# A change to a kernel

A Trainium2 kernel in Tile. Each change is traced through the code before it is run; then its result is given, and at the end why.

## The inputs

From the reference program:

~~~python
kernel_name = 'mk_cond_seq_d1_seqx_r2_a43de0'
~~~

The reference program's inputs, by name, type and shape:

~~~text
x: float32 [16, 512, 512]
cond_1024: float32 [16, 512]
mask_BxSxSx11_ik0: int32 [16, 512, 512, 11]
L0_cond_W_self: float32 [512, 1024]
L0_cond_b_self: float32 [512]
L0_cond_w_bias: float32 [11]
L0_cond_b_bias: float32 []
L0_cond_Wq: float32 [2, 512, 512]
L0_cond_bq: float32 [2, 512]
L0_cond_Wk: float32 [2, 512, 512]
L0_cond_bk: float32 [2, 512]
L0_cond_Wout: float32 [2, 16, 32, 512]
L0_cond_bout: float32 [2, 512]
~~~

## The kernel

This version passes the check below. Parts that the changes do not touch are left out, as marked.

~~~python
from contextlib import ExitStack
import concourse.bass as bass
import concourse.tile as tile
from concourse import mybir
from concourse._compat import with_exitstack
F32 = mybir.dt.float32
I32 = mybir.dt.int32
AF = mybir.ActivationFunctionType
ALU = mybir.AluOpType
AX = mybir.AxisListType
P = 128
NEG = -9000000000000000.0
@with_exitstack
def gat_kernel(
    ctx: ExitStack,
    tc: tile.TileContext,
    xT,
    xn,
    xkvT,
    qT,
    adj,
    wsT,
# ... lines 23 to 33 left out
):
    nc = tc.nc
    B, F, N = xT.shape
    NG, L = adj.shape[3], adj.shape[4]
    H, DH = 16, 32
    C = F // P
    HL = P // DH
    NT = N // P
    BM = B * NG
    S = 2 * NG
    W = H * S
    ND = NG - 1
    WD = H * 2 * ND
    R = P // HL
    HN = (N - NG) // 2
    SCALE = float(1.0 / DH**0.5)
    PSUM = bass.MemoryType.PSUM
    DRAM = bass.MemoryType.DRAM
    const = ctx.enter_context(tc.tile_pool(name="const", bufs=1))
    dram = ctx.enter_context(tc.tile_pool(name="dram", bufs=1, space=DRAM))
    late = ctx.enter_context(tc.tile_pool(name="late", bufs=1))
    load = ctx.enter_context(tc.tile_pool(name="load", bufs=2))
    sfp = ctx.enter_context(tc.tile_pool(name="sfp", bufs=3))
    msk = ctx.enter_context(tc.tile_pool(name="msk", bufs=2))
    ps_s = ctx.enter_context(tc.tile_pool(name="ps_s", bufs=2, space=PSUM))
    acc = {}
    def bank(name):
        return acc["pool"].tile([P, 512], F32, tag="acc", name=name)
    ctx.enter_context(tc.manual_schedule())
    ws_v = const.tile([P, C, F], F32, name="ws_v")
    ws_s = const.tile([P, 4, 2, F // 2], F32, name="ws_s")
    qw = const.tile([P, C, B], F32, name="qw")
    qwD = const.tile([P, 2, B], F32, name="qwD")
    wb_sb = const.tile([P, L], F32, name="wb_sb")
    bb_sb = const.tile([P, 1], F32, name="bb_sb")
    kvn = const.tile([P, C, BM], F32, name="kvn")
    g0 = const.tile([P, C, WD], F32, tag="g", name="g0")
    zero = const.tile([P, HL * 2 * DH], F32, name="zero")
    cq_d = dram.tile([B, H, 2, NG], F32, name="cq_d")
    EARLY = 5
    parts_of = ((0, EARLY), (EARLY, B))
    vw_d = [dram.tile([2, C, (hi - lo) * NG, P], F32, name=f"vw_d{lo}") for lo, hi in parts_of]
    bd_d = [dram.tile([C, hi - lo, 32, HL, 2, DH], F32, name=f"bd_d{lo}") for lo, hi in parts_of]
    g_d = dram.tile([C * C, P, B - 2, WD // C], F32, name="g_d")
    g1_d = dram.tile([C * C, P, WD // C], F32, name="g1_d")
    nz_d = dram.tile([B, N], F32, name="nz_d")
    xs, xns, rss, adjs, nzs, sfs, cqs, gs, vds = {}, {}, {}, {}, {}, {}, {}, {}, {}
    adds, fulls, wts, outs, held, conds, prods = {}, {}, {}, [], [None] * 3, {}, {}
    sums, parts, done, cleared = {}, {}, {}, []
    ksums, fsums, terms, weighs, smalls, cqD, nzD, outsum, outt, whole = [{} for _ in range(10)]
    def behind(one, other):
        if other is not None:
            info = mybir.DependencyInfo(mybir.DependencyClass.Sync, mybir.DependencyReason.DATA)
            tc.add_manual_dep(one.ins, other.ins.name, info, reason="loads in turn")
    def load_x(b, ks=range(C), ins=None):
        if ks[0] == 0:
            if b % 4 == 3:
                t = late.tile([P, B, HL, 2, ND], F32, tag="st", name=f"x{b}").rearrange("p b h d m -> p (b h d m)")
                xs[b] = t[:, : C * N].rearrange("p (c n) -> p c n", c=C)
            else:
                xs[b] = load.tile([P, C, N], F32, tag=f"x{b % 4}", name=f"x{b}", bufs=1)
        at = slice(ks[0], ks[-1] + 1)
        behind(nc.sync.dma_start(xs[b][:, at], xT[b].rearrange("(c p) n -> p c n", p=P)[:, at]), ins)
    def load_xn(b, h, ins=None, js=slice(0, 2)):
        if js.start == 0:
            xns[b, h] = load.tile([P, 2, F], F32, tag="xn", name=f"xn{b}_{h}")
        rows = xn[b].rearrange("(p h j) f -> p h j f", h=2, j=2)[:, h]
        behind(nc.sync.dma_start(xns[b, h][:, js], rows[:, js]), ins)
    def load_adj(b, h, ins=None, ts=slice(0, 2)):
        if ts.start == 0:
            adjs[b, h] = load.tile([P, 2, S * L], I32, tag="adj", name=f"adj{b}_{h}", bufs=3)
        a = adj[b, h * 2 * P : (h + 1) * 2 * P].rearrange("(t p) d m l -> p t (d m l)", p=P)
        behind(nc.sync.dma_start(adjs[b, h][:, ts], a[:, ts]), ins)
    def load_cq(b, ins=None):
        cqs[b] = load.tile([P, 2, HL, S], F32, tag="cq", name=f"cq{b}")
        for p in range(2):
            behind(nc.sync.dma_start(
                cqs[b][bass.ts(p, P // 2)].rearrange("p c h m -> p (c h m)"),
                cq_d[b : b + 1, bass.ts(p, H // 2)].rearrange("b h d m -> b (h d m)").partition_broadcast(P // 2),
            ), ins if p == 0 else None)
    def load_keys(b, ks=range(C), ins=None):
        if ks[0] == 0:
            gs[b] = (gp if b % 2 else const).tile([P, C, WD], F32, tag="g", name=f"g{b}", bufs=1)
        src = g1_d if b == 1 else g_d[:, :, b - 2]
        at = slice(C * ks[0], C * (ks[-1] + 1))
        to = gs[b].rearrange("p c (a w) -> p (c a) w", a=C)[:, at]
        behind(nc.sync.dma_start(to, src.rearrange("x p w -> p x w")[:, at]), ins)
    def load_values(b, ins=None, home=None):
        pool, tag = home or (gp, "vd")
        vds[b] = pool.tile([P, 2, HL, 2, DH], F32, tag=tag, name=f"vd{b}", bufs=1)
        for a in range(HL):
            of = bd_d[b >= EARLY][a // 2 * 2 : a // 2 * 2 + 2, b if b < EARLY else b - EARLY]
            behind(nc.sync.dma_start(
                vds[b][bass.ts(a, R)].rearrange("p c e i g -> p c (e i g)"), of.rearrange("c r e i g -> r c (e i g)")
            ), ins if a == 0 else None)
    def clear_first():
        n = C * EARLY * 32 // P
        nc.gpsimd.dma_start(
            bd_d[0].rearrange("c b r e i g -> (c b r) (e i g)").rearrange("(n p) w -> p n w", p=P),
            zero.unsqueeze(1).to_broadcast([P, n, HL * 2 * DH]),
        )
    def clear_rest(n, ins):
        rows = (B - EARLY) * 8
        to = bd_d[1][n // 2].rearrange("b r e i g -> (b r) (e i g)").rearrange("(n p) w -> p n w", p=rows)
        behind(nc.sync.dma_start(
            to[:, n % 2 * 2 : n % 2 * 2 + 2], zero[:rows].unsqueeze(1).to_broadcast([rows, 2, HL * 2 * DH])
        ), ins)
    def blocks(n):
# ... lines 142 to 144 left out
        for e in range(HL):
            for i in range(2):
                j = (e * S) // 32 + i
                for d in range(2):
                    lo = max(e * S + d * NG, 32 * j)
                    hi = min(e * S + (d + 1) * NG, 32 * j + 32)
                    if lo < hi:
                        m, r = lo - e * S - d * NG, lo - 32 * j
                        found.append((bb[:, r : r + hi - lo, e, i], vv[d, :, m : m + hi - lo, e]))
        return found
    def clears(b):
        at = cleared.count(b)
        cleared.append(b)
        if b < 3 and (b, at) != (0, 0):
            clear_rest(3 * b - 1 + at, done["exp" if at == 1 else "xsum"])
    def spill(n, queue=nc.sync):
        for _ in range(n):
            queue.dma_start(*copies.pop(0))
    def row_sum(b, j):
        if j == 0:
            rss[b] = msk.tile([P, 4], F32, tag="rs", name=f"rs{b}")
        t = xns[b, j // 2]
        nc.scalar.activation(t[:, j % 2], t[:, j % 2], AF.Identity, accum_out=rss[b][:, j : j + 1])
    def row_flag(b):
        t = rss[b, "flag"] = msk.tile([P, 4], F32, tag="nz4", name=f"nz4_{b}")
        nc.gpsimd.tensor_scalar(t, rss[b], 0.0, 0.0, ALU.is_equal, ALU.is_equal)
    def store_nz(b):
        nc.sync.dma_start(nz_d[b].rearrange("(p j) -> p j", j=4), rss.pop((b, "flag")))
    def load_nz(b, ins=None):
        nzs[b] = load.tile([P, N], F32, tag="nz", name=f"nz{b}")
        behind(nc.sync.dma_start(nzs[b], nz_d[b : b + 1].partition_broadcast(P)), ins)
    def row_sums(b):
        t = rss[b] = load.tile([P, 2, F], F32, tag="xn", name=f"rx{b}")[:, 0]
        nc.gpsimd.tensor_add(t, xs[b][:, 0], xs[b][:, 1])
        for k in range(2, C):
            nc.gpsimd.tensor_add(t, t, xs[b][:, k])
    def row_flags(b):
        ps = bank(f"ps_nz{b}")
        for a in range(HL):
            nc.tensor.matmul(ps[bass.ts(a, R), :N], ones[:, :R], rss[b], start=True, stop=True)
        nzs[b] = load.tile([P, N], F32, tag="nz", name=f"nz{b}")
        nc.vector.tensor_scalar(nzs[b], ps[:, :N], 0.0, None, ALU.not_equal)
    def weight_sums():
        (a11, a12), (a21, a22) = [[ws_v[:, 2 * j : 2 * j + 2, bass.ts(i, F // 2)] for j in range(2)] for i in range(2)]
        s1, s2, s3, s4 = (ws_s[:, i] for i in range(4))
        nc.gpsimd.tensor_add(s1, a21, a22)
        nc.gpsimd.tensor_sub(s2, s1, a11)
        nc.gpsimd.tensor_sub(s3, a11, a21)
        nc.gpsimd.tensor_sub(s4, a12, s2)
    def half(l):
        return slice(NG + l * HN, NG + (l + 1) * HN)
    def x_block(b, j, l):
        return xs[b][:, 2 * j : 2 * j + 2, half(l)]
    def x_sum(b, n):
        if b > 0:
            t = xsum.tile([P, 2, HN], F32, tag=f"t{n}", name=f"t{b}_{n}")
        else:
            if n == 1:
                held[0] = sfp.tile([P, C, N], F32, tag="sf", name="t0")
            t = held[0][:, n - 1, : 2 * HN].rearrange("p (k n) -> p k n", k=2)
        sums[b, n] = t
        one, two = {
            1: lambda: (x_block(b, 0, 1), x_block(b, 0, 0)),
            2: lambda: (x_block(b, 1, 1), sums[b, 1]),
            3: lambda: (x_block(b, 1, 1), x_block(b, 0, 1)),
            4: lambda: (x_block(b, 1, 0), sums[b, 2]),
        }[n]()
        done["xsum"] = nc.gpsimd.tensor_sub(t, one, two)
    def product(b, n):
# ... lines 214 to 222 left out
        x = x()
        home = "d" if n == 2 else "c" if n in (3, 5) else "a"
        first, last = n in (1, 2, 5), n in (2, 3, 4)
        if first:
            parts[b, home] = bank(f"ps_{home}{b}")
        for i in range(2):
            for k in range(2):
                for a in range(2):
                    at = i * P + a * P // 2
                    if isinstance(w, tuple):
                        lhs = ws_v[:, 2 * w[1] + k, bass.ds(w[0] * F // 2 + at, P // 2)]
                    else:
                        lhs = ws_s[:, w, k, bass.ds(at, P // 2)]
                    to = parts[b, home][bass.ts(a, P // 2)]
                    nc.tensor.matmul(
# ... lines 238 to 244 left out
    def partial(b, f, l):
        to = block(b, f, l)
        for i in range(2):
            done["partial"] = nc.vector.scalar_tensor_tensor(
                to[:, i], nzs[b][:, half(l)], qw[:, 2 * f + i, b : b + 1], parts[b, "a"][:, bass.ts(i, HN)],
                ALU.mult, ALU.add,
            )
    def block(b, f, l):
        return sfs[b][:, 2 * f : 2 * f + 2, half(l)]
    def joined(b, key, f, l):
        done["joined"] = nc.vector.tensor_add(
            block(b, f, l), parts[b, key][:, : 2 * HN].rearrange("p (i n) -> p i n", i=2), block(b, f, l)
        )
    def new_self(b):
        sfs[b] = sfp.tile([P, C, N], F32, tag="sf", name=f"sf{b}")
        nc.scalar.copy(sfs[b][:, :, :NG], kvn[:, :, bass.ts(b, NG)])
    def mask_mul(b, h, labels=range(11)):
        a = adjs[b, h].rearrange("p t (m l) -> p (t m) l", l=L)
        if labels[0] == 0:
            prods[b, h] = (msk if h == 0 or b == 0 else xsum).tile(
# ... lines 265 to 267 left out
        if b == 0:
            nc.scalar.copy(p[:, :, :L], a)
            nc.gpsimd.tensor_mul(p[:, :, :L], p[:, :, :L], wb_sb.unsqueeze(1).to_broadcast([P, 2 * S, L]))
        else:
            for l in labels:
                nc.scalar.activation(p[:, :, l], a[:, :, l], AF.Identity, scale=wb_sb[:, l : l + 1])
    def mask_count(b, h):
        a = adjs[b, h]
        cond = msk.tile([P, 2 * S], F32, tag="cond", name=f"cond{b}_{h}")
        done["count"] = nc.vector.tensor_reduce(cond, a.rearrange("p t (m l) -> p (t m) l", l=L), AX.X, ALU.add)
        nc.gpsimd.tensor_scalar(prods[b, h][:, :, L], cond, 0.0, NEG, ALU.is_le, ALU.mult)
    def mask_sum(b, h):
        add = conds[b, h] = msk.tile([P, 2 * S], F32, tag="add", name=f"add{b}_{h}")
        done["masks"] = nc.vector.tensor_reduce(add, prods.pop((b, h)), AX.X, ALU.add)
        adds[b, h] = msk.tile([P, HL, S], F32, tag=f"both{h}", name=f"both{b}_{h}")
    def mask_spread(b, h, quarters=range(4)):
        add = conds[b, h]
        for a in quarters:
            p, u = bass.ts(a // 2, P // 2), a % 2
            done["spread"] = nc.scalar.copy(
                adds[b, h][p].rearrange("p (t u) m -> p t u m", u=2)[:, :, u],
                add[bass.ts(u, P // 2)].rearrange("p (t m) -> p t m", t=2),
            )
    def key_block(b, f, c):
        return gs[b].rearrange("p k (q c w) -> p k q c w", q=2, c=2)[:, 2 * f : 2 * f + 2, :, c]
    def feat_block(b, f, l):
        return sfs[b][:, 2 * f : 2 * f + 2, bass.ts(l, N // 2)]
    def key_sum(b, n, engine=nc.gpsimd):
        if (b, n) == (0, 1):
            t = msk.tile([P, H * S], F32, tag="full", name="k0_1")[:, : 4 * WD // HL]
            ksums[b, n] = t.rearrange("p (k q w) -> p k q w", k=2, q=2)
        elif n < 3:
            ksums[b, n] = xsum.tile([P, 2, 2, WD // HL], F32, tag=f"k{n}", name=f"k{b}_{n}")
        to, one, two = {
            1: lambda: (ksums[b, 1], key_block(b, 0, 1), key_block(b, 0, 0)),
            2: lambda: (ksums[b, 2], key_block(b, 1, 1), ksums[b, 1]),
            3: lambda: (key_block(b, 0, 1), key_block(b, 1, 1), key_block(b, 0, 1)),
            4: lambda: (ksums[b, 2], key_block(b, 1, 0), ksums[b, 2]),
        }[n]()
        done["ksum"] = engine.tensor_sub(to, one, two)
    def feat_sum(b, n, engine=nc.gpsimd):
        if n < 4:
            fsums[b, n] = xsum.tile([P, 2, N // 2], F32, tag=f"f{n}", name=f"f{b}_{n}")
        if n == 1:
            engine.tensor_add(fsums[b, 1], feat_block(b, 0, 1), feat_block(b, 1, 1))
            return
        to, one, two = {
            2: lambda: (fsums[b, 2], fsums[b, 1], feat_block(b, 0, 0)),
            3: lambda: (fsums[b, 3], feat_block(b, 0, 0), feat_block(b, 0, 1)),
            4: lambda: (fsums[b, 2], feat_block(b, 1, 0), fsums[b, 2]),
        }[n]()
        done["fsum"] = engine.tensor_sub(to, one, two)
    def pair(name, n):
        return ps_s.tile([P, HL, N // 2], F32, tag=f"s{n % 2}", name=name, bufs=1)
    def wide(t):
        return t[:, :, : HL * S]
    def score_terms(slot, of, keys, ks, first=0, groups=range(4)):
        for g in groups:
            for k in ks:
                for p in range(2):
                    nc.tensor.matmul(
                        slot(g)[bass.ts(p, P // 2), : HL * S].rearrange("p (h m) -> p h m", m=NG)[:, :, 1:],
                        of(k)[:, bass.ds(first + g * P // 2, P // 2)],
                        keys(k, p).rearrange("p (h m) -> p h m", m=ND),
                        start=False, stop=k == ks[-1], skip_group_check=True,
                    )
    def score_product(b, n):
        of, keys, to = {
            1: lambda: (feat_block(b, 0, 0), key_block(b, 0, 0), "a"),
            2: lambda: (feat_block(b, 1, 0), key_block(b, 1, 0), "d"),
            3: lambda: (fsums[b, 2], key_block(b, 1, 1), "c"),
            4: lambda: (feat_block(b, 1, 1), ksums[b, 2], "a"),
            5: lambda: (fsums[b, 1], ksums[b, 1], "c"),
            6: lambda: (fsums[b, 2], ksums[b, 2], "a"),
            7: lambda: (fsums[b, 3], key_block(b, 0, 1), "a"),
        }[n]()
        score_terms(lambda g: terms[b, to][:, g], lambda k: of[:, k], lambda k, q: keys[:, k, q], range(2))
    def by_key(t, c):
        return t[:, c].rearrange("p h m -> p (h m)").unsqueeze(1).to_broadcast([P, HL, HL * S])
    def by_node(b, l):
        return adds[b, l].unsqueeze(2).to_broadcast([P, HL, HL, S])
    def split(t):
        return t.rearrange("p g (h m) -> p g h m", m=S)
    def seed_a(b):
        terms[b, "a"] = pair(f"ps_a{b}", b)
        nc.scalar.activation(wide(terms[b, "a"]), by_key(cqs[b], 0), AF.Copy)
    def seed_d(b):
        terms[b, "d"] = pair(f"ps_d{b}", b + 1)
        nc.scalar.activation(split(wide(terms[b, "d"])), by_node(b, 0), AF.Copy)
    def seed_c(b):
        terms[b, "c"] = accs.tile([P, HL, N // 2], F32, tag="c", name=f"ps_c{b}")
        nc.scalar.activation(wide(terms[b, "c"]), cqD[b].unsqueeze(1).to_broadcast([P, HL, HL * S]), AF.Copy)
    def full_block(b, c, l):
        t = (msk, xsum)[c].tile([P, 2 * S, L + 1], F32, tag="prod", name=f"full{b}_{c}{l}", bufs=1)
        t = whole[c, l] = t.rearrange("p m l -> p (m l)")[:, : HL * HL * S].rearrange("p (g w) -> p g w", g=HL)
        nc.gpsimd.tensor_add(split(t), cqs[b][:, c].unsqueeze(1).to_broadcast([P, HL, HL, S]), by_node(b, l))
    def seed_block(b, c, l, tiles):
        terms[c, l] = tiles
        n = HL // len(tiles)
        for i, t in enumerate(tiles):
            nc.scalar.activation(t[:, :, : HL * S], whole[c, l][:, bass.ts(i, n)], AF.Copy)
    def plain_scores(b, c, l, groups=range(4)):
        n = HL // len(terms[c, l])
        score_terms(
            lambda g: terms[c, l][g // n][:, g % n], lambda k: sfs[b][:, k, bass.ts(l, N // 2)],
            lambda k, q: gs[b][:, k].rearrange("p (q c w) -> p q c w", q=2, c=2)[:, q, c], range(C), groups=groups,
        )
    def weigh_plain(b, c, l, i=0):
        t = terms[c, l][i]
        n = t.shape[1]
        if i == 0:
            new_block(b, c, l)
        f = t[:, :, : HL * S].rearrange("p g (h m) -> p g h m", m=NG)
        mx = soft.tile([P, n, per // HL], F32, tag="mx", name=f"mx{b}_{c}{l}{i}")
        nc.vector.tensor_reduce(mx, f, AX.X, ALU.max)
        at = weighs[b, c, l][:, bass.ts(i, n)]
        nc.vector.tensor_sub(
            at.rearrange("p g (h m) -> p g h m", m=NG), f, mx.unsqueeze(3).to_broadcast([P, n, per // HL, NG])
        )
        nc.scalar.activation(at, at, AF.Exp)
    def total_part(b, c, l, i):
        f = weighs[b, c, l][:, bass.ts(i, 2)].rearrange("p g (h m) -> p (g h) m", m=NG)
        sm = smalls[i] = soft.tile([P, per // 2], F32, tag="sm", name=f"sm{b}_{c}{l}{i}")
        nc.vector.tensor_reduce(sm, f, AX.X, ALU.add)
        nc.vector.reciprocal(sm, sm)
    def normal_part(b, c, l, i, engine):
        f = weighs[b, c, l][:, bass.ts(i, 2)].rearrange("p g (h m) -> p (g h) m", m=NG)
        engine.tensor_mul(f, f, smalls.pop(i).unsqueeze(2).to_broadcast([P, per // 2, NG]))
    def turn_part(b, c, l, i):
        nc.vector.transpose(
            wts[b][:, c, l, bass.ts(i, W // 2)], weighs[b, c, l][:, bass.ts(i, 2)].rearrange("p g w -> p (g w)")
        )
    def key_bias(b):
        cqD[b] = msk.tile([P, HL * S], F32, tag="cqD", name=f"cqD{b}", bufs=1)
        c0, c1 = (cqs[b][:, c].rearrange("p h m -> p (h m)") for c in range(2))
        nc.gpsimd.tensor_sub(cqD[b], c1, c0)
    def new_block(b, c, l):
        t = weighs[b, c, l] = soft.tile([P, HL, HL * S], F32, tag="w", name=f"w{b}_{c}{l}", bufs=4)
        return t
    def taken(b, c, l, ins=None):
        behind(nc.scalar.activation(new_block(b, c, l), wide(terms[b, "a"]), AF.Copy), ins)
    def masked(b, c, l):
        t = split(weighs[b, c, l])
        done["masked"] = nc.gpsimd.tensor_add(t, t, by_node(b, l))
    def lowered(b, c, l):
        done["lowered"] = nc.vector.tensor_add(
            split(new_block(b, c, l)), split(wide(terms[b, "a"])), by_node(b, l)
        )
    def joined_with(b, key, c, l):
        t = weighs[b, c, l]
        done["mixed"] = nc.vector.tensor_add(t, wide(terms[b, key]), t)
    def heads(t):
        return t.rearrange("p g (h m) -> p (g h) m", m=NG)
    per = HL * H // 2
    def weigh(b, c, l, engine=None):
        f = heads(weighs[b, c, l])
        if engine is None:
            mx = terms[b + (c < l), "d"][:, 2 * c + l, bass.ds(HL * S, per)]
        else:
            mx = soft.tile([P, per], F32, tag="mx", name=f"mx{b}_{c}{l}")
        nc.vector.tensor_reduce(mx, f, AX.X, ALU.max)
        done["weigh"] = (engine or nc.vector).tensor_sub(f, f, mx.unsqueeze(2).to_broadcast([P, per, NG]))
    def expo(b, c, l):
        t = weighs[b, c, l]
        done["exp"] = nc.scalar.activation(t, t, AF.Exp)
    def total(b, c, l):
        sm = smalls[b, c, l] = soft.tile([P, per], F32, tag="sm", name=f"sm{b}_{c}{l}")
        nc.vector.tensor_reduce(sm, heads(weighs[b, c, l]), AX.X, ALU.add)
        done["sum"] = nc.vector.reciprocal(sm, sm)
    def normal(b, c, l):
        f = heads(weighs[b, c, l])
        done["normal"] = nc.gpsimd.tensor_mul(
            f, f, smalls.pop((b, c, l)).unsqueeze(2).to_broadcast([P, per, NG])
        )
    def turn(b, c, l):
        if b not in wts:
            wts[b] = work.tile([P, 2, 2, W], F32, tag="wt", name=f"wt{b}")
        done["turn"] = nc.vector.transpose(wts[b][:, c, l], weighs.pop((b, c, l)).rearrange("p g w -> p (g w)"))
    def new_outs(b, homes=None):
        homes = homes or ((accs, "f0"), (accs, "f1"), (accs, "c"))
        tiles = [
            pool.tile([P, 1 + (tag[0] != "f"), 512], F32, tag=tag, name=f"ps_o{b}_{tag}", bufs=1) for pool, tag in homes
        ]
        outsum.setdefault(b, []).extend(t[:, u] for t in tiles for u in range(t.shape[1]))
        return tiles
    def seed_out(b, a):
        done["seeded"] = nc.scalar.activation(
            outsum[b][a].rearrange("p (c n r) -> p c n r", c=2, r=R), spread_out(sfs[b], a), AF.Copy
        )
    def attend(b, spans=((0, 0, 2), (1, 0, 2))):
        vd = vds[b].rearrange("p c e i g -> p c (e i g)")
        pairs, ones = ((1, 2, 1), (5, 2, 3)), ((0, 1, 0), (3, 1, 2), (4, 1, 2), (7, 1, 4))
        runs = (ones, spans[:1]), (pairs, spans), (ones, spans[1:])
        for c, lo, hi, at, n, j in [(*span, *of) for group, those in runs for span in those for of in group]:
            for a in range(HL):
                r = bass.ts(a, R)
                nc.tensor.matmul(
                    outsum[b][a][bass.ds(at // 2 * DH, n * DH), bass.ds(c * N // 2 + lo * P, (hi - lo) * P)].rearrange(
                        "p (n r) -> p n r", r=R
                    ),
                    vd[r, c, bass.ds(at * DH, n * DH)],
                    wts[b][r, c, lo:hi].rearrange("p l (g w) -> p (l g) w", g=HL)[:, :, bass.ts(j, 32)],
                    start=False, stop=n == 1 + (c == 0), skip_group_check=True,
                )
    def spread_out(t, a):
        return t[:, a // 2 * 2 : a // 2 * 2 + 2].rearrange("p c (n u r) -> p c u n r", u=2, r=R)[:, :, a % 2]
    def finish(b, a):
        if b not in outt:
            outt[b] = work.tile([P, C, N], F32, tag="o", name=f"o{b}", bufs=1)
        done["out", a] = nc.vector.scalar_tensor_tensor(
            spread_out(outt[b], a), outsum[b][a].rearrange("p (c n r) -> p c n r", c=2, r=R), 0.0,
            spread_out(xs[b], a), ALU.max, ALU.add,
        )
    def relieve(b, a):
        if b not in outt:
            outt[b] = work.tile([P, C, N], F32, tag="o", name=f"o{b}", bufs=1)
        to = spread_out(outt[b], a)
        nc.scalar.activation(to, outsum[b][a].rearrange("p (c n r) -> p c n r", c=2, r=R), AF.Relu)
    def residual(b, a):
        to = spread_out(outt[b], a)
        nc.gpsimd.tensor_add(to, to, spread_out(xs[b], a))
    def end(b, p, c, engine, us=slice(0, 2)):
        to, of = (
            t[:, 2 * p + c].rearrange("p (n u r) -> p u n r", u=2, r=R)[:, us] for t in (outt[b], xs[b])
        )
        ps = ends[b][p][:, us, bass.ts(c, N // 2)].rearrange("p u (n r) -> p u n r", r=R)
        if engine is nc.vector:
            for u in range(us.stop - us.start):
                nc.vector.scalar_tensor_tensor(to[:, u], ps[:, u], 0.0, of[:, u], ALU.max, ALU.add)
        elif engine is nc.scalar:
            nc.scalar.activation(to, ps, AF.Relu)
        else:
            engine.tensor_add(to, to, of)
    def add_rows(b, p, c, engine):
        to = outt[b][:, 2 * p + c]
        engine.tensor_add(to, to, xs[b][:, 2 * p + c])
    def store(b, cs, ins=None):
        for c in cs:
            behind(nc.sync.dma_start(out[b, bass.ts(c, P)], outt[b][:, c]), ins)
    def feed_a(b):
        t, _ = parts[b] = [accs.tile([P, 512], F32, tag=f"f{i}", name=f"ps_f{b}_{i}") for i in range(2)]
        for i in range(2):
            nc.scalar.activation(t[:, bass.ts(i, HN)], nzs[b][:, half(0)], AF.Copy, scale=qw[:, 2 + i, b : b + 1])
    def feed_d(b):
        for i in range(2):
            nc.scalar.activation(
                parts[b][1][:, bass.ts(i, HN)], nzs[b][:, half(0)], AF.Copy, scale=qwD[:, i, b : b + 1]
            )
    def flag_difference(b):
        nzD[b] = xsum.tile([P, HN], F32, tag="nzD", name=f"nzD{b}")
        nc.gpsimd.tensor_sub(nzD[b], nzs[b][:, half(1)], nzs[b][:, half(0)])
    def feed_c(b):
        for i in range(2):
            nc.scalar.activation(parts[b][1][:, bass.ts(i, HN)], nzD[b], AF.Copy, scale=qw[:, 2 + i, b : b + 1])
    def feed(b, j):
        return parts[b][j][:, : 2 * HN].rearrange("p (i n) -> p i n", i=2)
    def self_product(b, n):
        w, x = {
# ... lines 526 to 534 left out
        for i in range(2):
            for k in range(2):
                for a in range(2):
                    at = i * P + a * P // 2
                    if isinstance(w, tuple):
                        lhs = ws_v[:, 2 * w[1] + k, bass.ds(w[0] * F // 2 + at, P // 2)]
                    else:
                        lhs = ws_s[:, w, k, bass.ds(at, P // 2)]
                    nc.tensor.matmul(
                        parts[b][n in (2, 3, 5)][bass.ts(a, P // 2), bass.ts(i, HN)], lhs, x[:, k],
                        start=False, stop=k == 1, skip_group_check=True,
                    )
    def self_sum(b, n):
        if n < 4:
            sums[b, n] = xsum.tile([P, 2, HN], F32, tag=f"t{n}", name=f"t{b}_{n}")
        to, one, two = {
            1: lambda: (sums[b, 1], x_block(b, 0, 1), x_block(b, 0, 0)),
            2: lambda: (sums[b, 2], x_block(b, 1, 1), sums[b, 1]),
            3: lambda: (sums[b, 3], x_block(b, 1, 1), x_block(b, 0, 1)),
            4: lambda: (sums[b, 2], x_block(b, 1, 0), sums[b, 2]),
        }[n]()
        done["xsum"] = nc.gpsimd.tensor_sub(to, one, two)
    def self_copy(b, f, l):
        done["copied"] = nc.scalar.activation(block(b, f, l), feed(b, 0), AF.Copy)
    def self_join(b, f, l):
        done["joined"] = nc.vector.tensor_add(block(b, f, l), feed(b, 1), block(b, f, l))
    def self_lift(b):
        for i in range(2):
            done["lift"] = nc.vector.scalar_tensor_tensor(
                block(b, 0, 1)[:, i], nzs[b][:, half(1)], qwD[:, i, b : b + 1],
                parts[b][0][:, bass.ts(i, HN)], ALU.mult, ALU.add,
            )
    with tc.tile_pool(name="setup", bufs=1) as sp, tc.tile_pool(name="ps_acc", bufs=4, space=PSUM) as acc["pool"]:
        wq_sb = sp.tile([P, 2, C, F], F32, name="wq_sb")
        wo_sb = sp.tile([P, 2, C, F], F32, name="wo_sb")
        khD = sp.tile([P, 2 * C, B * ND], F32, name="khD")
        kvT = sp.tile([P, C, BM], F32, name="kvT")
        q_sb = sp.tile([P, C, B], F32, name="q_sb")
        sel = sp.tile([P, B], F32, name="sel")
        bs_sb = sp.tile([P, C], F32, name="bs_sb")
        bk_sb = sp.tile([P, 2, C], F32, name="bk_sb")
        bq_sb = sp.tile([P, 2, C], F32, name="bq_sb")
        bqw = sp.tile([P, 2, C], F32, name="bqw")
        bqbd = sp.tile([P, 2, C, DH], F32, name="bqbd")
        ones = sp.tile([P, P], F32, name="ones")
        br_sb = sp.tile([P, F], F32, name="br_sb")
        ws_q = load.tile([P, C, F], F32, tag="x2", name="ws_q", bufs=1)
        wk_sb = [sfp.tile([P, C, F], F32, tag="sf", name=f"wk{d}") for d in range(2)]
        kvD = sfp.tile([P, C, N], F32, tag="sf", name="kvD")[:, :, : B * ND]
        with tc.tile_pool(name="setup_k", bufs=1) as sk:
            xkv = sk.tile([P, C, BM], F32, name="xkv")
            nzk = sk.tile([P, BM], F32, name="nzk")
            rsk = sk.tile([P, BM], F32, name="rsk")
            nc.vector.memset(ones, 1.0)
            ps_q = ps_s.tile([P, 2, 512], F32, tag="s0", name="ps_q4", bufs=1)
# ... lines 590 to 593 left out
            for k in range(C):
                nc.gpsimd.affine_select(
                    out=sel, in_=sel, pattern=[[-1, B]], compare_op=ALU.not_equal, fill=1.0,
                    base=-k * DH, channel_multiplier=1,
                )
            warm = bank("ps_warm")
            for _ in range(7):
                nc.tensor.matmul(warm[:, :P], ones, ones, start=True, stop=True)
            def rows(sb, src, queue=nc.sync):
                queue.dma_start(sb, src.rearrange("(c p) f -> p c f", p=P))
            def kv_rows(k):
                rows(xkv[:, k : k + 1], xkvT[bass.ts(k, P)])
            def weight_rows(k, queue):
                rows(ws_v[:, k : k + 1], wsT[bass.ts(k, P)], queue)
            for k in range(C - 1):
                kv_rows(k)
                weight_rows(k, nc.scalar)
            nc.sync.dma_start(q_sb, qT)
            for k in range(2):
                rows(ws_q[:, 2 * k : 2 * k + 2], wsT[F + 2 * k * P : F + (2 * k + 2) * P])
                if k == 0:
                    kv_rows(C - 1)
            weight_rows(C - 1, nc.sync)
            for d in range(2):
                rows(wk_sb[d], wkT[d])
            nc.sync.dma_start(bs_sb, b_self)
            nc.sync.dma_start(bk_sb, bk)
            for d in range(2):
                rows(wq_sb[:, d], wq[d])
            nc.sync.dma_start(br_sb, b_row.partition_broadcast(P))
            load_x(0)
            nc.sync.dma_start(wb_sb, w_bias.partition_broadcast(P))
            load_adj(0, 0)
            nc.sync.dma_start(bq_sb, bq)
            nc.sync.dma_start(bb_sb, b_bias.partition_broadcast(P))
            for d in range(2):
                rows(wo_sb[:, d], woT[d])
# ... lines 631 to 636 left out
            def kv_terms(fc, k):
                nc.tensor.matmul(
                    kv_ps[fc][:, :BM], ws_v[:, k, bass.ts(fc, P)], xkv[:, k],
                    start=(k == 0), stop=(k == C - 1),
                )
# ... lines 642 to 644 left out
            for k in range(C):
                nc.tensor.matmul(
                    ps_q[bass.ds(k * DH, B), 0], q_sb[:, k], ws_q[:, k], start=True, stop=True
                )
            ps_n = ps_s.tile([P, 2, 512], F32, tag="s1", name="ps_nk", bufs=1)[:, 0]
            nc.tensor.matmul(ps_n[:, :BM], ones, rsk, start=True, stop=True)
            q4 = sk.tile([P, F], F32, name="q4")
# ... lines 652 to 658 left out
            for fc in range(C):
                qp = sk.tile([P, B, NG], F32, tag="qp", name=f"qp{fc}", bufs=4)
                engine = nc.gpsimd if fc else nc.vector
                engine.tensor_mul(
                    qp, nzk.rearrange("p (b m) -> p b m", m=NG),
# ... lines 664 to 677 left out
            def key_rows(d, jc, ks=range(C)):
                if ks[0] == 0 and (d, jc) not in of:
                    of[d, jc] = bank(f"ps_k{d}{jc}")
                ps = of[d, jc]
                for k in ks:
                    for a in range(HL):
                        nc.tensor.matmul(
                            ps[bass.ts(a, R), : B * ND], wk_sb[d][:, k, bass.ds(jc * P + a * R, R)], kvD[:, k],
                            start=(k == 0), stop=(k == C - 1),
                        )
                if len(ks) == C:
                    key_end(d, jc)
            def key_end(d, jc):
                by = bk_sb[:, d, jc : jc + 1]
                nc.vector.tensor_scalar(khD[:, d * C + jc], of[d, jc][:, : B * ND], by, by, ALU.add, ALU.subtract)
            early = ps_s.tile([P, 2, 512], F32, tag="s0", name="ps_k", bufs=1)
            of = {(d, 0): early[:, d] for d in range(2)}
            def bias_terms(d, c):
                t = msk.tile([P, H * S], F32, tag="full", name=f"bqt{d}{c}")[:, :F]
                nc.vector.scalar_tensor_tensor(
                    t, wq_sb[:, d, c], 1.0, br_sb, ALU.mult, ALU.mult, accum_out=bqw[:, d, c : c + 1],
                )
            def biases():
                nc.vector.tensor_add(bqw, bqw, bq_sb)
                for hl in range(HL):
                    nc.scalar.activation(
                        bqbd[bass.ts(hl, DH), :, :, hl], bqw[bass.ts(hl, DH)], AF.Copy, scale=SCALE
                    )
        with tc.tile_pool(name="setup_g", bufs=3) as sg:
# ... lines 707 to 724 left out
            ended = []
            def values(t, ds, k):
                rows = min(P, BM - t * P)
                if k == 0:
# ... lines 729 to 738 left out
            def value_pieces():
                while ended:
                    t, ds, ps = ended.pop()
                    rows = min(P, BM - t * P)
                    v = msk.tile([P, H * S], F32, tag="full", name=f"v{t}{ds[0]}")[:, :F]
# ... lines 744 to 751 left out
            stages = {"c": load.tile([P, 2, F], F32, tag="xn", name="c")}
            nc.gpsimd.memset(stages["c"][:, :, :BM], 0.0)
            def keys(runs):
                pairs = [ps_s.tile([P, 2, 512], F32, tag=f"s{i}", name=f"ps_g{runs[0]}{i}", bufs=1) for i in range(2)]
# ... lines 756 to 773 left out
                for fc, hg, d, lo, hi in runs:
                    n = (hi - lo) * ND
                    if (fc, hg) not in stages:
                        stages[fc, hg] = (late if hg == C - 1 else sg).tile([P, B, HL, 2, ND], F32, tag="st", name=f"st{fc}{hg}")
# ... lines 778 to 792 left out
            def block_product(n):
                product(0, n)
                f, args = {
                    1: (partial, (0, 0, 0)), 2: (joined, (0, "d", 0, 0)), 6: (partial, (0, 0, 1)),
                    7: (partial, (0, 1, 1)), 5: (joined, (0, "c", 1, 1)), 4: (partial, (0, 1, 0)),
                    3: (joined, (0, "c", 0, 1)),
                }[n]
                f(*args)
# ... lines 801 to 831 left out
            for n, runs in enumerate(bursts):
# ... lines 833 to 837 left out
                if n == 0:
                    bo_rows = load.tile([P, C, N], F32, tag="x2", name="bo_rows", bufs=1)
# ... lines 840 to 891 left out
    accs = ctx.enter_context(tc.tile_pool(name="ps_loop", bufs=1, space=PSUM))
    soft = ctx.enter_context(tc.tile_pool(name="soft", bufs=2))
    gp = ctx.enter_context(tc.tile_pool(name="gp", bufs=1))
    xsum = ctx.enter_context(tc.tile_pool(name="xsum", bufs=1))
    work = ctx.enter_context(tc.tile_pool(name="work", bufs=2))
    with tc.manual_schedule():
# ... lines 898 to 901 left out
        for b in range(B - 1):
            one, two, more, further = b > 0, b > 1, b + 1 < B, b + 2 < B
            def at(yes, f, *args):
                if yes:
                    f(*args)
# ... lines 907 to 984 left out
            if b == 1:
                load_keys(2, range(2, 3), done["lowered"])
                total(1, 0, 0)
                normal(1, 0, 0)
            at(more, load_keys, b + 1, range(3, 4), done["sum" if b == 1 else "lowered"])
            at(two, turn, b - 1, 0, 1)
            at(two and more, load_cq, b + 1, done.get("turn"))
# ... lines 992 to 1053 left out
            weigh(b, 1, 0)
            at(one, new_outs, b - 1)
            at(one, seed_out, b - 1, 2)
            at(one, seed_out, b - 1, 3)
            expo(b, 1, 0)
            def rounds(b):
                turn(b, 1, 1)
                at(further, load_adj, b + 2, 0, done["turn"], slice(1, 2))
                if one:
# ... lines 1063 to 1066 left out
                    if b in (3, 4, 5):
                        spill(1)
                    seed_out(b - 1, 0)
                    if more:
                        self_join(b + 1, 0, 1)
                        if further:
                            feat_sum(b + 1, 1)
                        else:
                            full_block(b + 1, 0, 0)
                    seed_out(b - 1, 1)
                total(b, 1, 0)
                at(further, load_adj, b + 2, 1, done["sum"], slice(0, 1))
# ... lines 1079 to 1081 left out
            if one:
                attend(b - 1)
                at(further, feat_sum, b + 1, 2)
                normal(b, 1, 0)
            if more:
                if further:
                    seed_a(b + 1)
                    seed_d(b + 1)
                else:
                    full_block(b + 1, 1, 0)
                    seed_block(b + 1, 0, 0, [pair(f"ps_a{b + 1}", b + 1)])
# ... lines 1093 to 1123 left out
        seed_block(b, 0, 1, [pair("ps_l", 1)])
        ends = {o: new_outs(o, ((accs, "c"),))}
        outt[o] = load.tile([P, C, N], F32, tag="x0", name=f"o{o}", bufs=1)
        seed_out(o, 0)
        seed_out(o, 1)
        load_values(o)
        load_values(b, home=(xsum, "k1"))
        total(b, 0, 0)
        normal(b, 0, 0)
        full_block(b, 1, 1)
        residual(b - 2, 3)
        store(b - 2, range(2, 4))
        plain_scores(b, 0, 1)
        weigh_plain(b, 1, 0)
        ends[o] += new_outs(o, ((ps_s, "s0"),))
        seed_out(o, 2)
        seed_out(o, 3)
        seed_block(b, 1, 1, [accs.tile([P, 2, N // 2], F32, tag=f"f{i}", name=f"ps_e{i}") for i in range(2)])
        attend(o)
        turn(b, 0, 0)
        total(b, 1, 0)
        normal(b, 1, 0)
        plain_scores(b, 1, 1, range(2))
        weigh_plain(b, 0, 1)
        ends[b] = new_outs(b, ((ps_s, "s1"),))
        turn(b, 1, 0)
        for c in range(2):
            end(o, 1, c, nc.scalar)
        seed_out(b, 0)
        seed_out(b, 1)
        total(b, 0, 1)
        normal(b, 0, 1)
        add_rows(o, 1, 0, nc.gpsimd)
        end(o, 0, 0, nc.vector)
        end(o, 0, 1, nc.vector, slice(0, 1))
        ends[b] += new_outs(b, ((ps_s, "s0"),))
        seed_out(b, 3)
        end(o, 0, 1, nc.scalar, slice(1, 2))
        end(o, 0, 1, nc.gpsimd, slice(1, 2))
        store(o, (0, 2, 1))
        plain_scores(b, 1, 1, range(2, 4))
        weigh_plain(b, 1, 1, 0)
        seed_out(b, 2)
        turn(b, 0, 1)
        total_part(b, 1, 1, 0)
        normal_part(b, 1, 1, 0, nc.gpsimd)
        add_rows(o, 1, 1, nc.gpsimd)
        store(o, (3,))
        weigh_plain(b, 1, 1, 1)
        turn_part(b, 1, 1, 0)
        attend(b, ((0, 0, 2), (1, 0, 1)))
        total_part(b, 1, 1, 1)
        normal_part(b, 1, 1, 1, nc.vector)
        turn_part(b, 1, 1, 1)
        spare = const.tile([P, C, WD], F32, tag="g", name=f"o{b}", bufs=1).rearrange("p c w -> p (c w)")
        outt[b] = spare[:, : C * N].rearrange("p (c n) -> p c n", c=C)
        def send(queue, c):
            queue.dma_start(out[b, bass.ts(c, P)], outt[b][:, c])
        for p in (1, 0):
            end(b, p, 0, nc.scalar)
            add_rows(b, p, 0, nc.gpsimd if p else nc.vector)
            send(nc.sync, 2 * p)
        attend(b, ((1, 1, 2),))
        for p in (1, 0):
            end(b, p, 1, nc.vector)
            send(nc.sync, 2 * p + 1)
def kernel(**inputs):
    import numpy as np
    import concourse.bacc as bacc
    from concourse.bass_utils import run_bass_kernel_spmd
    given = {k: np.asarray(v) for k, v in inputs.items()}
    x = given["x"]
    mask = given["mask_BxSxSx11_ik0"]
    w = {k[len("L0_cond_"):]: v for k, v in given.items() if k.startswith("L0_cond_")}
    B, N, F = x.shape
    NG = 20
    def chunked(a):
        return np.moveaxis(a.reshape(*a.shape[:-1], F // P, P), -1, 0)
    host = {
        "xT": x.transpose(0, 2, 1),
        "xn": x,
# ... lines 1205 to 1221 left out
    for name, a in host.items():
        a = np.ascontiguousarray(a)
        arrays[f"in_{name}"] = a
        args.append(nc.dram_tensor(f"in_{name}", a.shape, mybir.dt.from_np(a.dtype), kind="ExternalInput").ap())
    args.append(nc.dram_tensor("out_T", (B, F, N), F32, kind="ExternalOutput").ap())
    with tile.TileContext(nc) as tc:
        gat_kernel(tc, *args)
    r = run_bass_kernel_spmd(nc, [arrays], core_ids=[0])
    return np.ascontiguousarray(np.asarray(r.results[0]["out_T"]).transpose(0, 2, 1))
~~~

## The check

Each version is built for the chip and then run in the instruction-level simulator with its race detector on. The run must end, and the outputs must be finite and agree with the reference within bounds. A version can fail by a data race, a semaphore race, a deadlock, NaN or inf, wrong values, a read of memory that it has not written, or a refusal by the build. The simulator fills memory that was never written with NaN and refuses most reads of bytes that still belong to an earlier tile. Tile gives a tile its slot at its first write; tiles of one tag take their slots in the order in which the code first writes them, while other ready work may be reordered; a deadlock over slots is found when the kernel is built.

## Change 1, to the kernel above

~~~diff
--- before.py
+++ after.py
@@ -387,9 +387,10 @@
         nc.scalar.activation(at, at, AF.Exp)
     def total_part(b, c, l, i):
         f = weighs[b, c, l][:, bass.ts(i, 2)].rearrange("p g (h m) -> p (g h) m", m=NG)
-        sm = smalls[i] = soft.tile([P, per // 2], F32, tag="sm", name=f"sm{b}_{c}{l}{i}")
+        sm = soft.tile([P, per // 2], F32, tag="sm", name=f"sm{b}_{c}{l}{i}")
+        smalls[i] = terms[c, l][i][:, 0, bass.ds(HL * S, per // 2)] if i else sm
         nc.vector.tensor_reduce(sm, f, AX.X, ALU.add)
-        nc.vector.reciprocal(sm, sm)
+        nc.vector.reciprocal(smalls[i], sm)
     def normal_part(b, c, l, i, engine):
         f = weighs[b, c, l][:, bass.ts(i, 2)].rearrange("p g (h m) -> p (g h) m", m=NG)
         engine.tensor_mul(f, f, smalls.pop(i).unsqueeze(2).to_broadcast([P, per // 2, NG]))
@@ -454,19 +455,19 @@
         done["seeded"] = nc.scalar.activation(
             outsum[b][a].rearrange("p (c n r) -> p c n r", c=2, r=R), spread_out(sfs[b], a), AF.Copy
         )
-    def attend(b, spans=((0, 0, 2), (1, 0, 2))):
+    def attend(b, spans=((0, 0, 2 * HL), (1, 0, 2 * HL)), banks=range(HL)):
         vd = vds[b].rearrange("p c e i g -> p c (e i g)")
         pairs, ones = ((1, 2, 1), (5, 2, 3)), ((0, 1, 0), (3, 1, 2), (4, 1, 2), (7, 1, 4))
         runs = (ones, spans[:1]), (pairs, spans), (ones, spans[1:])
         for c, lo, hi, at, n, j in [(*span, *of) for group, those in runs for span in those for of in group]:
-            for a in range(HL):
+            for a in banks:
                 r = bass.ts(a, R)
                 nc.tensor.matmul(
-                    outsum[b][a][bass.ds(at // 2 * DH, n * DH), bass.ds(c * N // 2 + lo * P, (hi - lo) * P)].rearrange(
+                    outsum[b][a][bass.ds(at // 2 * DH, n * DH), bass.ds(c * N // 2 + lo * R, (hi - lo) * R)].rearrange(
                         "p (n r) -> p n r", r=R
                     ),
                     vd[r, c, bass.ds(at * DH, n * DH)],
-                    wts[b][r, c, lo:hi].rearrange("p l (g w) -> p (l g) w", g=HL)[:, :, bass.ts(j, 32)],
+                    wts[b][r, c].rearrange("p l (g w) -> p (l g) w", g=HL)[:, lo:hi, bass.ts(j, 32)],
                     start=False, stop=n == 1 + (c == 0), skip_group_check=True,
                 )
     def spread_out(t, a):
@@ -1171,19 +1172,24 @@
         store(o, (3,))
         weigh_plain(b, 1, 1, 1)
         turn_part(b, 1, 1, 0)
-        attend(b, ((0, 0, 2), (1, 0, 1)))
-        total_part(b, 1, 1, 1)
-        normal_part(b, 1, 1, 1, nc.vector)
-        turn_part(b, 1, 1, 1)
+        attend(b, ((0, 0, 8),))
+        attend(b, ((1, 0, 4),), range(2))
         spare = const.tile([P, C, WD], F32, tag="g", name=f"o{b}", bufs=1).rearrange("p c w -> p (c w)")
         outt[b] = spare[:, : C * N].rearrange("p (c n) -> p c n", c=C)
         def send(queue, c):
             queue.dma_start(out[b, bass.ts(c, P)], outt[b][:, c])
         for p in (1, 0):
             end(b, p, 0, nc.scalar)
-            add_rows(b, p, 0, nc.gpsimd if p else nc.vector)
-            send(nc.sync, 2 * p)
-        attend(b, ((1, 1, 2),))
+        add_rows(b, 1, 0, nc.gpsimd)
+        send(nc.sync, 2)
+        attend(b, ((1, 0, 6),), range(2, 4))
+        attend(b, ((1, 4, 6),), range(2))
+        total_part(b, 1, 1, 1)
+        normal_part(b, 1, 1, 1, nc.vector)
+        turn_part(b, 1, 1, 1)
+        add_rows(b, 0, 0, nc.vector)
+        send(nc.sync, 0)
+        attend(b, ((1, 6, 8),))
         for p in (1, 0):
             end(b, p, 1, nc.vector)
             send(nc.sync, 2 * p + 1)
~~~

### Trace

1. The hunks, in order.
- `total_part`: `smalls[1]` becomes columns `HL*S .. HL*S+per//2` of group 0 of the PSUM tile `terms[1,1][1]` (`ps_e1`, tag `f1`). The reciprocal writes there. For i=0 it stays in SBUF `sm`.
- `attend`: spans are now in units of R instead of P, and a `banks` argument is added. The `wts` slice moves after the rearrange.
- Tail: the attends of the last b are split into five calls. `total_part/normal_part/turn_part(…,1)` move later, the `end(b,p,0,scalar)` reads precede the c=1 matmuls of banks 2 and 3, and `add_rows`/`send` are regrouped.

2. Numbers. HL=4, R=32, NG=20, S=40, HL*S=160, per=4*16/2=32, W=640. `bank` is [P,512] and `outsum` columns are `c n r` with c=2, so N=512, N//2=256, C=4. `ps_e{i}` is [P,2,256] fp32, 2 KiB, one bank. `wts[b]` is [P,2,2,640], and for each c the view `(l g) w` is [8,160].

3. Does the default `attend` still address the same elements? Old span (c,0,2): columns c*256+0, length 2*128=256, with `wts` l=0:2 giving 8 groups. New span (c,0,8): columns c*256, length 8*32=256, groups 0:8. These are identical, so `attend(b-1)` and `attend(o)` do not change. In the `pairs` tuple j reaches 3 and in `ones` j reaches 4, so `ts(4,32)` ends at 160, inside w.

4. With a single span, `runs` gives `ones` over `spans[:1]`, `pairs` over `spans`, and an empty third run. All six (at,n,j) entries therefore run once per span per bank. The passing code's `attend(b, ((1,1,2),))` had this shape as well, but the count closes it on its own: 4 ones plus 2 pairs.

5. Coverage for the last b.
- c=0: groups 0..8 on banks 0..3, once.
- c=1, banks 0 and 1: groups 0..4, then 4..6, then 6..8.
- c=1, banks 2 and 3: groups 0..6, then 6..8.
Every (c, group, bank) is hit exactly once, with no gap and no repeat. All matmuls have `start=False`, so a repeat would have doubled a term. Output columns for (1,4,6) are 256+128..256+192, and for (1,0,6) 256..448, both within 512.

6. Who writes `wts[b][:,1]` groups before they are read? Groups 0..4 are l=0, written by `turn(b, 1, 0)`. Groups 4..6 are l=1, g=0,1, which is `wts[b][:, 1, 1, ts(0, 320)]`, written by `turn_part(b,1,1,0)` just before the first new attend. Groups 6..8 are `ts(1,320)`, written by `turn_part(b,1,1,1)`, which precedes `attend(b, ((1,6,8),))`. For (1,0,6) the flat group step is 160: l steps 640=4*160, so group 5 ends at 640+320 within c=1, and that range is written. The c=0 groups come from `turn(b,0,0)` and `turn(b,0,1)`, both earlier. No unwritten byte is read.

7. `stop=n == 1 + (c == 0)`: for c=1 the ones carry stop and are now followed by pairs without it. The Trainium skill, page "PSUM — Partial Sum Buffer", states that the last-matmul flag behaves like no flag and leaves the written-bits alone. The calls keep `skip_group_check=True`, so the sums do not depend on where stop falls.

8. Written-bits of the output banks. The seeds from `seed_out` survive only where the bits are set, and no hunk adds a `start=True` matmul. The added VectorE write into `ps_e1` cannot clear a bit, because the same page says VectorE and ScalarE writes neither set nor clear them. The bit state of every bank is therefore what it was before the change.

9. Is the new PSUM operand legal? `nc.vector.reciprocal(smalls[1], sm)` has an SBUF input and an fp32 PSUM output at element 160, 16 wide (160..176 < 256). That is a 4-byte write at byte 640, which VectorE may make. `normal_part(b,1,1,1,nc.vector)` then has `f` in SBUF and one tensor input from PSUM, within the limit of one. GpSimd has no PSUM access, but `normal_part(b,1,1,0,nc.gpsimd)` pops `smalls[0]`, which is `sm` in SBUF because of the `if i else sm` branch.

10. Are columns 160..176 free, and written before they are read? `seed_block` writes `t[:, :, :160]`, `score_terms` writes `[: HL*S]`, and `weigh_plain` reads `[:160]`. The region is disjoint from all three. The reciprocal writes it under the name `ps_e1` before the multiply reads it. Tag `f1` is still held by `ps_e1`, since the final `new_outs` calls use `s1` and `s0` and nothing later claims `f1`. `terms[1,1]` was set by `seed_block(b,1,1,[…])` as a list of two tiles, so index 1 exists.

11. Is there a bank conflict on `ps_e1`? TensorE last wrote it in `plain_scores(b,1,1,range(2,4))`. The VectorE reduce and subtract in `weigh_plain(b,1,1,1)` read it and wait on those matmuls. The reciprocal sits behind them on VectorE and depends on the `tensor_reduce` over `weighs`, itself behind the Exp. No other engine touches the bank afterwards. Tile places the wait between the reciprocal and the multiply from the read-after-write on the tile.

12. Output banks. `end(b,1,0,scalar)` reads columns 0..256 of both banks of `ends[b][1]` (a=2,3), and `end(b,0,0,scalar)` reads a=0,1. `attend(…(1,0,6), range(2,4))` and `attend(…(1,4,6), range(2))` then write columns 256 onward of those banks. These are same-bank pairs of two engines within one tile, which Tile serializes in program order: matmuls, then ScalarE, then matmuls. The c=0 columns are complete after `attend(b, ((0,0,8),))`, which comes before both reads.

13. Row tiles. Bank a always takes operands from partitions `ts(a,R)`, so each bank sees one row tile, and the split leaves that mapping alone.

14. Slots and deadlock. `spare` takes tag `g` at its first write, `end(b,1,0,scalar)`, after `gs[b]`'s readers, the last being `plain_scores(…range(2,4))`, earlier in program order. That write now precedes `total_part(…,1)`, which needs tag `sm` (bufs=2). The prior `sm` tiles were released by `normal(b,0,1)` and `normal_part(…,0)`, neither of which depends on `spare`. All edges point forward in program order, so no cycle forms.

15. Outputs. Chunk 2 goes `end(b,1,0)`, `add_rows(b,1,0)`, `send(2)`. Chunk 0 goes `end(b,0,0)`, `add_rows(b,0,0)`, `send(0)`. Chunks 3 and 1 follow the final attend through the VectorE `end`. Each residual is added once and all four chunks are sent.

16. The left-out lines are not needed for any of these steps.

17. Weighing. No fault was found. The riskiest new access is the reciprocal written into `ps_e1` and read back by `normal_part`. It is closed by `if i else sm` together with `normal_part(b, 1, 1, 1, nc.vector)`, which keep GpSimd off PSUM and leave one PSUM input on VectorE. The next riskiest is the read of groups 4..6 in `attend(b, ((1,0,6),), range(2,4))`, closed by `turn_part(b, 1, 1, 0)`. The version is expected to pass.

Verdict before the run: it passes the check (chance of passing: 88 in 100).

### Result

The version passed the check. It also gave the right result on a Trainium2 chip.

## Why change 1 passed

A near version failed with a data race:

~~~text
PsumBankConflict: PSUM bank conflict (core 0): PE WRITE(ps_o15_0_7384) and the earlier PE WRITE(ps_o15_0_7384) both use PSUM bank 2, partitions 0-31, and nothing orders them: the earlier instruction is PE instruction #3883 and engine PE is only synchronized with PE instructions through #3866. PSUM collision: two Tensor Engine matmuls from different row tiles (stationary operands at SBUF partitions 0 and 32, tiling mode 32x32) write the same PSUM bank quadrant (partitions 0-31 and 0-31) without ordering. The PE array runs different row tiles of one tiling mode concurrently; on trn2 this is NRT error 1004 (PSUM_COLLISION) at 4 or more fp32 columns per matmul and silently wrong sums at 1-2 colu [cut]
~~~

From that version to this one (the hunks that bear on the fault; 4 others are left out):

~~~diff
--- before.py
+++ after.py
@@ -456,22 +456,15 @@
             outsum[b][a].rearrange("p (c n r) -> p c n r", c=2, r=R), spread_out(sfs[b], a), AF.Copy
         )
-    def new_last(b, i):
-        tile_ = ps_s.tile([P, 2, 512], F32, tag=f"s{1 - i}", name=f"ps_o{b}_{i}", bufs=1)
-        lasts.setdefault(b, []).append(tile_)
-    def seed_last(b, p, c):
-        nc.scalar.activation(sums_of(b, p, c), rows_of(sfs[b], 2 * p + c), AF.Copy)
-    def place(b, a, c):
-        if b in lasts:
-            return lasts[b][c][:, a // 2, bass.ts(a % 2, N // 2)]
-        return outsum[b][a][:, bass.ts(c, N // 2)]
-    def attend(b, spans=((0, 0, 2 * HL), (1, 0, 2 * HL))):
+    def attend(b, spans=((0, 0, 2 * HL), (1, 0, 2 * HL)), banks=range(HL)):
         vd = vds[b].rearrange("p c e i g -> p c (e i g)")
         pairs, ones = ((1, 2, 1), (5, 2, 3)), ((0, 1, 0), (3, 1, 2), (4, 1, 2), (7, 1, 4))
         runs = (ones, spans[:1]), (pairs, spans), (ones, spans[1:])
         for c, lo, hi, at, n, j in [(*span, *of) for group, those in runs for span in those for of in group]:
-            for a in range(HL):
+            for a in banks:
                 r = bass.ts(a, R)
                 nc.tensor.matmul(
-                    place(b, a, c)[bass.ds(at // 2 * DH, n * DH), lo * R : hi * R].rearrange("p (n r) -> p n r", r=R),
+                    outsum[b][a][bass.ds(at // 2 * DH, n * DH), bass.ds(c * N // 2 + lo * R, (hi - lo) * R)].rearrange(
+                        "p (n r) -> p n r", r=R
+                    ),
                     vd[r, c, bass.ds(at * DH, n * DH)],
                     wts[b][r, c].rearrange("p l (g w) -> p (l g) w", g=HL)[:, lo:hi, bass.ts(j, 32)],
@@ -1158,10 +1147,10 @@
         plain_scores(b, 1, 1, range(2))
         weigh_plain(b, 0, 1)
-        new_last(b, 0)
+        ends[b] = new_outs(b, ((ps_s, "s1"),))
         turn(b, 1, 0)
         for c in range(2):
             end(o, 1, c, nc.scalar)
-        seed_last(b, 0, 0)
-        seed_last(b, 1, 0)
+        seed_out(b, 0)
+        seed_out(b, 1)
         total(b, 0, 1)
         normal(b, 0, 1)
@@ -1169,6 +1158,6 @@
         end(o, 0, 0, nc.vector)
         end(o, 0, 1, nc.vector, slice(0, 1))
-        new_last(b, 1)
-        seed_last(b, 0, 1)
+        ends[b] += new_outs(b, ((ps_s, "s0"),))
+        seed_out(b, 3)
         end(o, 0, 1, nc.scalar, slice(1, 2))
         end(o, 0, 1, nc.gpsimd, slice(1, 2))
~~~

The rule that decides the case is on the Trainium skill's page "PSUM — Partial Sum Buffer", and the message agrees with it. TensorE writes from different row tiles of one tiling mode may not share a bank and quadrant without ordering. Such a pair raises error 1004 at four or more fp32 columns.

In `attend`, `r = bass.ts(a, R)` takes the operands from partition 32·a, so each `a` is its own row tile. The near version's `place` returned `lasts[b][c][:, a // 2, bass.ts(a % 2, N // 2)]`, which puts a=0 and a=1 into two halves of one bank. The entry `(0, 1, 0)` writes partitions 0-31 with a 32x32 tile. For c=0 this matches the message: `ps_o15_0`, stationary operands at partitions 0 and 32, both writing partitions 0-31. Disjoint columns do not separate them. The near version on a chip: not run.

The same matmul loop stands in the passing version. It is protected by the destination `outsum[b][a]`, because `new_outs(b, ((ps_s, "s1"),))` and the `"s0"` call hand out one 512-column bank per `a` through `t[:, u]`. The new spans and `banks` alter only the columns and which `a` run. The five tail calls cover each group 0..8 of both c once per bank, so no `start=False` term is doubled.

The trace in hindsight. Step 13 decided it: one row tile per bank. Step 17 ranked other accesses riskier and left this one out.

Step 14 is false in "after `gs[b]`'s readers, the last being `plain_scores(…range(2,4))`". The name `ps_o15_0` gives b=15, and `(gp if b % 2 else const)` puts `gs[15]` in `gp`. `spare` comes from `const` and follows an even-numbered key tile, likely `gs[14]`, whose readers come earlier. No cycle forms either way.

Step 16, "not needed for any of these steps", is false. The value of b that step 14 needs is set in left-out lines.

The pass settles step 12's reliance on Tile ordering the ScalarE reads against the matmuls.

To carry over. When a change re-splits or re-homes the PSUM outputs of matmuls whose operands start at different 32-partition offsets, list the bank and quadrant that each offset writes. Check that two offsets never share one in the same tiling mode without a wait or an explicit drain between them, even at disjoint columns.
